# A change to a kernel

A Trainium2 kernel in raw Bass. Each change is traced through the code before it is run; then its result is given, and at the end why.

## The inputs

From the reference program:

~~~python
kernel_name = 'mk_gnn_ffn_d1_gnn_r32_4f9da9'
~~~

The reference program's inputs, by name, type and shape:

~~~text
x: float32 [3125, 256]
src: int32 [53125]
dst: int32 [53125]
L0_gnn_W_self: float32 [256, 256]
L0_gnn_W_neigh: float32 [256, 256]
L0_gnn_b: float32 [256]
L0_ffn_gate_w: float32 [256, 16]
L0_ffn_gate_b: float32 [16]
L0_ffn_w1: float32 [16, 256, 512]
L0_ffn_b1: float32 [16, 512]
L0_ffn_w2: float32 [16, 512, 256]
L0_ffn_b2: float32 [16, 256]
L0_ffn_gamma: float32 [256]
L0_ffn_beta: float32 [256]
~~~

## The kernel

This version passes the check below. Parts that the changes do not touch are left out, as marked.

~~~python
import concourse.bass as bass
from concourse import mybir
from contextlib import ExitStack
N = 3125
D = 256
E = 53125
NEXP = 16
F = 512
EPS = 1e-5
P = 128
KC = D // P
FC = F // P
BT = 125
NB = N // BT
NG = 5
EW = E // BT
GD = 5
NGRP = N // GD
NSEG = 5
BG = BT // GD
QT = 4
NQ = NSEG * P // QT
# ... lines 23 to 29 stand in the diff
UNMATCHED = NSEG * P * P - E
DIV = 4195.0
DIV_BITS = 19
HS = 2 * D + 2
AGGW = N + P
WSS = 16.0
WS1 = 16.0
WS2 = 64.0
NITEM = NEXP + (2 * N - NEXP) // P
SKIP = 1 << 20
ARENA = 8176
# ... lines 41 to 46 stand in the diff
STATS_BEFORE = {2: 2, 9: 3, 15: 4}
WINDOWS_BEFORE = 8
TURN_WINDOWS_BEFORE = 12
TAIL = [2, 4, 6, 6, 4, 3]
TAIL_AT = [sum(TAIL[:q]) for q in range(len(TAIL) + 1)]
NT = len(TAIL)
PIECES = [(b, min(b + 2, TAIL_AT[q + 1])) for q in range(NT) for b in range(TAIL_AT[q], TAIL_AT[q + 1], 2)]
GK = NEXP + 1
PSPLIT = 112
def build(nc, x, src, dst, w_self, w_neigh, gnn_b, gate_w, gate_b, w1, b1, w2, b2, gamma, beta, out):
# ... lines 57 to 61 left out
    with ctx:
        def sb(name, shape, dt=f32):
            return ctx.enter_context(nc.sbuf_tensor(name, shape, dt))
        def sem(name):
            return ctx.enter_context(nc.semaphore(name))
# ... lines 67 to 71 left out
        W1 = sb("W1", [P, NEXP, 2, KC, F], f16)
        W2 = sb("W2", [P, NEXP, 2, FC, D], f16)
        AGG = sb("AGG", [P, KC + 1, AGGW])
# ... lines 75 to 81 left out
        mhalf = sb("mhalf", [P, 8])
# ... lines 83 to 87 left out
        gw = sb("gw", [P, KC, NEXP])
        gb_b = sb("gb_b", [BT, NEXP])
        beta_b = sb("beta_b", [BT, D])
# ... lines 91 to 103 left out
        rstds = sb("rstds", [BT, NB])
# ... lines 105 to 107 left out
        def part(words):
            a = at[0]
            at[0] += words
            assert at[0] <= ARENA, at[0]
            return arena[:, a:a + words]
        w1_f = W1[:, :, :, :, :].rearrange("p e s c f -> p (e s c f)").bitcast(f32)
        w2_f = W2[:, :, :, :, :].rearrange("p e s c f -> p (e s c f)").bitcast(f32)
        agg_f = AGG[:, :, :].rearrange("p k c -> p (k c)")
        LASTW = (NEXP - 1) * KC * F
        X = w2_f[0:BT, 0:NB * D].rearrange("p (b d) -> p b d", d=D)
        H = w2_f[0:BT, NB * D:2 * NB * D].rearrange("p (b d) -> p b d", d=D)
        assert 2 * NB * D <= LASTW
        pro = [0]
        def scratch(words):
            a = pro[0]
            pro[0] += words
            assert pro[0] <= LASTW, pro[0]
# ... lines 125 to 137 left out
        below = [scratch((EW + 1) // 2).bitcast(f16)[:, 0:EW] for _ in range(NSEG)]
# ... lines 139 to 150 left out
        wsnf = scratch(KC * 2 * D).rearrange("p (k d) -> p k d", k=KC)
        wsn = scratch(2 * KC * 2 * D // 2).bitcast(f16).rearrange("p (a k d) -> p a k d", a=2, k=KC)
        brow_f = scratch(2 * D)[0:33, :]
        brow = scratch(D)[0:33, :].bitcast(f16)
        bias_one = scratch(64)[0:33, :].bitcast(f16)[:, 0:BT]
        b1rows = scratch(P)[0:NEXP * FC, :]
        hT = [scratch(2 * KC * P // 2).bitcast(f16).rearrange("p (a k t) -> p a k t", a=2, k=KC) for _ in range(4)]
        stats0 = scratch(NB * 6)[0:BT, :].rearrange("p (b s) -> p b s", s=6)
        mv0 = scratch(NB * 2)[0:BT, :].rearrange("p (b s) -> p b s", s=2)
        rstd0, nmr0, *tmp0 = [scratch(NB)[0:BT, :] for _ in range(4)]
        iota_f = scratch(P)
        lower_f = scratch(BT)[0:BT, :]
        fb_node = scratch(FBT)[0:BT, :].bitcast(i32)
        fb_acc = scratch(D + 1)[0:BT, :]
        fb_deg = scratch(2)[0:BT, :]
        fb_f = w2_f[0:BT, NB * D:NB * D + FBT * (D + P // 2)]
        fb_msg = [fb_f[:, u * D:(u + 1) * D].bitcast(f16) for u in range(FBT)]
        fb_sel = [fb_f[:, FBT * D + u * P // 2:FBT * D + (u + 1) * P // 2].bitcast(f16) for u in range(FBT)]
        assert FBT * (D + P // 2) <= NB * D
        AT = [agg_f[:, v * NB * P // 2:(v + 1) * NB * P // 2].bitcast(f16).rearrange("p (h d) -> p h d", d=P) for v in range(2)]
        assert NB * P <= AGGW
        own = agg_f[0:BT, AGGW:AGGW + NB * D].rearrange("p (b d) -> p b d", d=D)
        row_tok = agg_f[0:BT, AGGW:AGGW + NB * D].bitcast(f16).rearrange("p (b v k c) -> p b v k c", v=2, k=2, c=P)[:, :, 0, :, :]
        row_blk = agg_f[0:BT, AGGW:AGGW + NB * D].bitcast(f16).rearrange("p (b v k c) -> p b v k c", v=2, k=2, c=P)[:, :, 1, :, :]
        HW = part(NB * HS // 2).bitcast(f16).rearrange("p (b w) -> p b w", w=HS)
        edges = part(NQ * QT).bitcast(f16).rearrange("p (q h u) -> p q h u", h=2, u=QT)
        xx = part(2 * D).rearrange("p (a d) -> p a d", d=D)
# ... lines 178 to 186 stand in the diff
        rowi2 = part(2)[0:BT, :].bitcast(i32)
        block1 = part(NB)[0:BT, :]
# ... lines 189 to 206 stand in the diff
        at_e = part(BK * NEXP)[0:BT, :].rearrange("p (b k e) -> p b k e", k=2, e=NEXP)
        eq = part(BK * NITEM // 2)[0:BT, :].bitcast(f16).rearrange("p (j i) -> p j i", i=NITEM)
        itemf = part(BK)[0:BT, :]
        tile_of = part(BK)[0:BT, :].bitcast(i32)
        cnt, ntile, pincl, tile0, upto, scr = [part(NEXP) for _ in range(6)]
        cnti = part(NEXP).bitcast(i32)
        slot_id = part(NITEM)
# ... lines 214 to 218 left out
        xT = part(2 * 2 * KC * P // 2).bitcast(f16).rearrange("p (s a k t) -> p s a k t", s=2, a=2, k=KC)
# ... lines 220 to 222 left out
        hl = part(2 * F // 2).bitcast(f16).rearrange("p (s t) -> p s t", t=F)
        yo = part(4 * D).rearrange("p (s d) -> p s d", d=D)
        WPLACE = 2 * KC * F + 4 * FC * D
        agg_w = agg_f[:, AFTER_GT:AFTER_GT + WPLACE].bitcast(f16)
        w1e = agg_w[:, 0:4 * KC * F].rearrange("p (s a k f) -> p s a k f", s=2, a=2, k=KC)
        w2e = agg_w[:, 4 * KC * F:2 * WPLACE].rearrange("p (s a c d) -> p s a c d", s=4, a=2, c=FC)
        at[0] = 0
        part(4 * D + 4 * P + 2 * FC + 2 * F + 2 * F + 4 * D)
        wstg3 = arena[:, at[0]:at[0] + KC * F]
        wstg4 = agg_f[:, 0:KC * F]
# ... lines 233 to 239 left out
        assert AFTER_GT + WPLACE + D <= (KC + 1) * AGGW
# ... lines 241 to 244 left out
        Z = w2_f[:, 0:NB * 2 * D].rearrange("p (b k d) -> p b k d", k=2, d=D)
# ... lines 246 to 254 left out
        mv3 = [part(TM * 2)[0:BT, :].rearrange("p (b s) -> p b s", s=2) for _ in range(2)]
        rstd3 = [part(TM)[0:BT, :] for _ in range(2)]
        tmp3 = [part(TM)[0:BT, :] for _ in range(2)]
        last_tmp = part(2 * TM)[0:BT, :]
        def xb(lo, hi):
            if hi <= TAIL_AT[2]:
                return XB_EARLY[0:BT, lo:hi, :]
            if hi <= TAIL_AT[4]:
                return XB_MID[0:BT, lo - TAIL_AT[2]:hi - TAIL_AT[2], :]
            return XB_LATE[0:BT, lo - TAIL_AT[4]:hi - TAIL_AT[4], :]
        PS = ctx.enter_context(nc.psum_tensor("PS", [P, 8, 512], f32))
# ... lines 266 to 269 left out
        p_hT = [PS[:, v, 0:KC * P].rearrange("p (k t) -> p k t", t=P)[:, :, 0:BT] for v in range(2)]
        p_hw = [PS[0:BT, 2 + v, :] for v in range(4)]
# ... lines 272 to 276 left out
        p_xT = PS[:, 6, 0:KC * P].rearrange("p (k t) -> p k t", t=P)
# ... lines 278 to 280 left out
        p_xT2 = PS[:, 0, 0:KC * P].rearrange("p (k t) -> p k t", t=P)
# ... lines 282 to 286 left out
        p_x16 = [PS[:, s, 0:256].bitcast(f16).rearrange("p (a k t) -> p a k t", a=2, k=KC) for s in range(2)]
# ... lines 288 to 309 left out
        x_loaded = [sem(f"x_loaded{c}") for c in range(NPRO)]
        x_stats = sem("x_stats")
        rsqrt_steps = sem("rsqrt_steps")
# ... lines 313 to 317 left out
        hw_summed = sem("hw_summed")
# ... lines 319 to 324 left out
        fb_gathered = [sem(f"fb_gathered{u}") for u in range(FBT)]
# ... lines 326 to 329 left out
        fb_moved = sem("fb_moved")
        bounds_made = sem("bounds_made")
        dve_step = sem("dve_step")
        waits_passed = sem("waits_passed")
        loop_open = sem("loop_open")
        oh_ready = sem("oh_ready")
# ... lines 336 to 348 stand in the diff
        xt_lo = sem("xt_lo")
        xx_stored = sem("xx_stored")
        xh_stored = sem("xh_stored")
        xtT_made = sem("xtT_made")
        xtT_copied = sem("xtT_copied")
        logits = sem("logits")
# ... lines 355 to 412 left out
        DMA = 16
        def carry(engine):
            engine.sem_inc(waits_passed, 1)
        def counted_link(engine, signal, base):
            n = [0]
            def link(ins, alone=False):
                n[0] += 1
                ins.then_inc(signal, 1)
                engine.wait_ge(signal, base + n[0])
                if alone:
                    carry(engine)
            return link, n
        def rsqrt(v, link, var, tmp, y, eps=None):
            if eps is None:
                link(v.tensor_scalar(tmp[0], var, EPS, None, ALU.add))
            else:
                link(v.tensor_tensor(tmp[0], var, eps, ALU.add))
            link(v.tensor_scalar(tmp[1].bitcast(i32), tmp[0].bitcast(i32), 1, None, ALU.logical_shift_right))
            link(v.tensor_scalar(y.bitcast(i32), tmp[1].bitcast(i32), -1.0, float(0x5F3759DF), ALU.mult, ALU.add))
            for c in range(3):
                link(v.scalar_tensor_tensor(tmp[1], y, -0.5, y, ALU.mult, ALU.mult))
                link(v.tensor_tensor(tmp[1], tmp[1], tmp[0], ALU.mult))
                link(v.scalar_tensor_tensor(y, tmp[1], 1.5, y, ALU.add, ALU.mult))
        def rsqrt_column(v, link, var, vs, t, y):
            link(v.scalar_tensor_tensor(vs, quads[0:BT, :], var, quads_eps[0:BT, :], ALU.mult, ALU.add))
            link(v.tensor_scalar(t.bitcast(i32), vs[:, 0:1].bitcast(i32), 1, None, ALU.logical_shift_right))
            link(v.tensor_scalar(y.bitcast(i32), t.bitcast(i32), -1.0, float(0x5F3759DF) - 2.0 ** 31, ALU.mult, ALU.add))
            for c in range(3):
                link(v.scalar_tensor_tensor(t, y, vs[:, c:c + 1], y, ALU.mult, ALU.mult))
                link(v.scalar_tensor_tensor(y, t, 3.0, y, ALU.subtract, ALU.mult))
        def run_item(job, n, ahead, m):
            k = n + ahead
            if m is not None:
# ... lines 446 to 448 left out
        def is_last(j):
            return isinstance(j, int) and j == NB - 1
        def is_late(j):
            return isinstance(j, int) and j >= NB - 2
        def in_end(j):
            return isinstance(j, int) and j >= NB - 3
        def xx_of(j):
            return xx2 if is_last(j) else xx
# ... lines 457 to 464 stand in the diff
                bs = slice(PRO_AT[c], PRO_AT[c + 1])
                for ps in HALVES:
                    sp.dma_start(X[ps, bs, :], x_b[ps, bs, :]).then_inc(x_loaded[c], DMA)
            for t, e in ((gw[:, :, :], gate_w.rearrange("(k p) e -> p k e", p=P)),
                         (gb_b[:, :], gate_b.rearrange("(a d) -> a d", a=1).to_broadcast([BT, NEXP])),
                         (beta_b[:, :], beta.rearrange("(a d) -> a d", a=1).to_broadcast([BT, D])),
                         (b1rows, b1.rearrange("e (c f) -> (e c) f", f=P))):
                sp.dma_start(t, e).then_inc(const_loaded, DMA)
            sp.sem_inc(xx_stored, DMA)
            sp.sem_inc(xh_stored, DMA)
            def xx_store(j):
                sp.wait_ge(x1_ready, j + 1)
                sp.dma_start(out[j * BT:(j + 1) * BT, :], xx_of(j)[0:BT, 0, :]).then_inc(xx_stored, DMA)
            def xh_store(j):
# ... lines 479 to 498 stand in the diff
            xx_store(NB - 1)
            xh_store(NB - 1)
            def xb_load(q):
                bs = slice(TAIL_AT[q], TAIL_AT[q + 1])
                for ps in HALVES:
                    sp.dma_start(xb(bs.start, bs.stop)[ps], out_b[ps, bs, :]).then_inc(xb_loaded[q], DMA)
            sp.wait_ge(last_lo, 2)
            sp.wait_ge(x16_made, 4)
            xb_load(0)
            xb_load(1)
            sp.wait_ge(b2_zeroed, 1)
            for g0 in (0, 32, 64):
                sp.dma_start(b2f[g0:g0 + NEXP, :], b2).then_inc(tail_loaded, DMA)
                sp.dma_start(b2f[g0 + NEXP:g0 + GK, :], beta.rearrange("(a d) -> a d", a=1)).then_inc(tail_loaded, DMA)
            sp.dma_start(gamma_b, gamma.rearrange("(a d) -> a d", a=1).to_broadcast([BT, D])).then_inc(tail_loaded, DMA)
            sp.wait_ge(gates_made, 1)
            xb_load(2)
            xb_load(3)
            sp.wait_ge(w2_copied, NITEM)
            for q in range(4, NT):
                xb_load(q)
            for s in range(4):
                sp.wait_ge(yo_out[s], NITEM // 4 * DMA)
            for q in range(NT):
                bs = slice(TAIL_AT[q], TAIL_AT[q + 1])
                for ps in HALVES:
                    sp.dma_start(Z[ps, bs, :, :], z_b[ps, bs, :, :]).then_inc(z_loaded[q], DMA)
            bs = slice(TAIL_AT[NT - 1], NB)
            sp.wait_ge(out_ready, 1)
            for ps in HALVES:
                sp.dma_start(out_b[ps, bs, :], Y[ps, bs, :]).then_inc(last_stored, DMA)
            sp.wait_ge(last_stored, 2 * DMA)
            sp.wait_ge(out_stored, (NT - 1) * 2 * DMA)
        @block.gpsimd
        def _(pool):
# ... lines 534 to 543 left out
            g.memset(bias_one, 1.0).then_inc(consts_made, 1)
            g.memset(mhalf[:, :], -0.5).then_inc(consts_made, 1)
# ... lines 546 to 557 left out
            def node_scales(c):
                bs = slice(PRO_AT[c], PRO_AT[c + 1])
                y, t0, t1 = rstd0[:, bs], tmp0[0][:, bs], tmp0[1][:, bs]
                link, _ = counted_link(pool, rsqrt_steps, 7 * c)
                pool.wait_ge(x_moments, c + 1)
                link(g.tensor_scalar(t0, mv0[:, bs, 1], EPS, None, ALU.add))
                link(g.tensor_tensor(y, t0, mhalf[0:BT, 0:PRO[c]], ALU.pow))
                link(g.tensor_tensor(t1, y, y, ALU.mult))
                link(g.tensor_tensor(t1, t1, t0, ALU.mult))
                link(g.tensor_scalar(t1, t1, -0.5, 1.5, ALU.mult, ALU.add))
                link(g.tensor_tensor(y, y, t1, ALU.mult))
                link(g.tensor_tensor(t1, mv0[:, bs, 0], y, ALU.mult))
                g.tensor_scalar(nmr0[:, bs], t1, -1.0, None, ALU.mult).then_inc(x_stats, 1)
            node_scales(0)
            pool.wait_ge(starts_made, 1)
            for s in range(NSEG):
# ... lines 574 to 580 stand in the diff
            g.memset(HW[:, :, 2 * D:HS], 1.0).then_inc(cleared, 1)
            pool.wait_ge(flag_ready, 1)
            flag = pool.value_load(irregular[0:1, 0:1], min_val=0, max_val=1)
            with pool.If(flag == 1):
                pool.wait_ge(hw_lo, NB)
                pool.wait_ge(h_turned, NB)
                g.dma_start(hw_b, HW[0:BT, :, 0:2 * D]).then_inc(fb_table, DMA)
                g.dma_start(srow, src.rearrange("(p c) -> p c", c=EW)).then_inc(fb_rows, DMA)
                pool.wait_ge(fb_table, DMA)
                with pool.Fori(0, NB) as w:
                    with pool.Fori(0, FB_ROUNDS) as r:
                        pool.wait_ge(fb_staged, FB_ROUNDS * w + r + 1)
                        carry(pool)
                        for u in range(FBT):
                            g.indirect_dma_start(fb_msg[u], None, hw_tab[:, :],
                                                 bass.IndirectOffsetOnAxis(ap=fb_node[:, u:u + 1], axis=0)
                                                 ).then_inc(fb_gathered[u], DMA)
                pool.wait_ge(fb_ended, 1)
            def fetch(n):
                pool.wait_ge(x16_copied, n + 1)
                g.indirect_dma_start(xsr[:, n % 4, :].bitcast(f16), None, xh_tab[:, :],
                                     bass.IndirectOffsetOnAxis(ap=tok_of[:, n:n + 1], axis=0)).then_inc(xs_in[n % 4], DMA)
            def send(n):
# ... lines 604 to 611 stand in the diff
                g.tensor_tensor(xh[0:BT, 1, :], xt, xh[0:BT, 0, :], ALU.subtract).then_inc(xt_lo, 1)
            pool.wait_ge(tok_of_made, 1)
            pool.wait_ge(xx_stored, (NB + 1) * DMA)
            pool.wait_ge(xh_stored, (NB + 1) * DMA)
            for n in range(FETCH_AHEAD):
                fetch(n)
            g.memset(b2f, 0.0).then_inc(b2_zeroed, 1)
# ... lines 619 to 624 left out
            def row_scales(q):
                s, n = q % 2, TAIL[q]
                y, t0, t1 = rstd3[s][:, 0:n], tmp3[0][:, 0:n], tmp3[1][:, 0:n]
                link, _ = counted_link(pool, scale_steps, 5 * q)
# ... lines 629 to 632 left out
                link(g.tensor_tensor(y, t0, mhalf[0:BT, 0:n], ALU.pow))
# ... lines 634 to 649 left out
        def _(act):
# ... lines 651 to 662 left out
            a.activation(wsn[:, 0, :, :], wsnf, ACT.Copy, scale=WSS).then_inc(wsn_hi, 1)
            for k in range(NB + 3):
                b = k
                if b < NB:
                    if b in PRO_AT:
                        act.wait_ge(x_stats, PRO_AT.index(b) + 1)
                    a.activation(H[:, b, :], X[:, b, :], ACT.Identity, bias=nmr0[:, b:b + 1], scale=rstd0[:, b:b + 1]).then_inc(h_made, 1)
                b = k - 1
                if 0 <= b < NB:
                    act.wait_ge(h_turned, b + 1)
                    if b >= 4:
                        act.wait_ge(hw_summed, b - 3)
                    a.activation(hT[b % 4][:, 0, :, 0:BT], p_hT[b % 2], ACT.Copy).then_inc(hT_hi, 1)
                if b == TURN_WINDOWS_BEFORE + 1:
                    act.wait_ge(edges_turned, 1)
                    for h in range(2):
                        a.activation(edges[:, :, h, :], p_edges[h].rearrange("p (q u) -> p q u", u=QT), ACT.Copy).then_inc(edges_out, 1)
                    a.activation(b1T[:, :], p_b1, ACT.Copy).then_inc(b1_out, 1)
                b = k - 3
                if 0 <= b < NB:
                    act.wait_ge(hw_summed, b + 1)
                    a.activation(HW[0:BT, b, 0:D], p_hw[b % 4][:, D:2 * D], ACT.Copy).then_inc(hw_hi, 1)
            def A_evict(j, s):
                if j >= NB:
                    return
                n = min(QT, BG - QT * s)
                act.wait_ge(tiles_done, BG * j + QT * s + n)
                if j >= 2 and s == 0:
# ... lines 691 to 696 stand in the diff
                a.activation(xh[0:BT, 0, :], xx_of(j)[0:BT, 1, :], ACT.Copy).then_inc(xt_hi, 1)
            def xtT_out(j):
                act.wait_ge(xtT_made, j + 2)
                to, of = (xtT2, p_xT2) if is_last(j) else (xtT, p_xT)
                a.activation(to, of[:, :, 0:BT], ACT.Copy).then_inc(xtT_copied, 1)
# ... lines 702 to 729 stand in the diff
                act.wait_ge(last_loaded, 2 * DMA)
                a.activation(w[:, NEXP - 1, 0, :, :].rearrange("p k f -> p (k f)"), src_f, ACT.Copy, scale=scale).then_inc(last_hi, 1)
            act.wait_ge(delta, 1)
            a.activation(ratio[:, :], ratio[:, :], ACT.Exp).then_inc(ratio_made, 1)
            def x_out(s, m):
                n = 4 * m + s
                act.wait_ge(x16_made, n + 1)
                act.wait_ge(l1_done, n + 1)
                a.activation(xT[:, s % 2, :, :, :], p_x16[s % 2], ACT.Copy).then_inc(x16_copied, 1)
            def relu(s, m):
# ... lines 740 to 743 left out
                for c in range(FC):
                    ins = a.activation(hr[:, s % 2, c * P:(c + 1) * P], p_h[s % 2][:, c * P:(c + 1) * P], ACT.Relu,
                                       bias=b1e[:, s % 2, c:c + 1], scale=1.0 / WS1)
                ins.then_inc(relu_done, 1)
            def high(s, m):
# ... lines 749 to 751 left out
                a.activation(hh[:, s % 2, :], hr[:, s % 2, :], ACT.Copy).then_inc(hi_split, 1)
            def weigh(s, m):
# ... lines 754 to 757 left out
                a.activation(yo[:, s, :], p_y[s % 2], ACT.Copy).then_inc(yo_ready, 1)
# ... lines 759 to 766 left out
            for n in range(-3, NITEM):
                act_step(n)
                if n == 9:
                    act.wait_ge(gates_made, 1)
                    for c in (0, 64):
                        a.activation(G3[:, :, c:c + GK], gates, ACT.Copy).then_inc(g3_hi, 1)
            for lo in range(0, NB, 8):
                hi = min(lo + 8, NB)
                act.wait_ge(gT_made, lo // 8 + 1)
                a.activation(gT[:, lo:hi, 0:BT], p_gT[:, lo:hi, 0:BT], ACT.Copy).then_inc(gT_copied, 1)
            act.wait_ge(w1_copied, NITEM)
            for lo, hi in PIECES:
                for b in range(lo, hi):
                    ins = a.activation(diag_r[:, b, :], ident[0:BT, 0:BT], ACT.Copy, scale=ratio[:, b:b + 1])
                ins.then_inc(diag_r_made, 1)
            for q in range(NT - 1):
                act.wait_ge(scales_made, q + 1)
                act.wait_ge(centred, q + 1)
                for b in range(TAIL_AT[q], TAIL_AT[q + 1]):
                    c = b - TAIL_AT[q]
                    ins = a.activation(Y[0:BT, b, :], Z[0:BT, b, 0, :], ACT.Copy, scale=rstd3[q % 2][:, c:c + 1])
                ins.then_inc(normed, 1)
        @block.tensor
        def _(pe):
# ... lines 791 to 797 left out
            def turn_h(b):
                pe.wait_ge(h_made, b + 1)
                if b >= 2:
                    pe.wait_ge(hT_lo, b - 1)
                for k in range(KC):
                    ins = t.transpose(p_hT[b % 2][:, k, :], H[:, b, k * P:(k + 1) * P], ident[0:BT, 0:BT])
                ins.then_inc(h_turned, 1)
            def project(b):
                pe.wait_ge(hT_lo, b + 1)
# ... lines 807 to 817 stand in the diff
                    for s in range(NSEG):
                        t.transpose(p_edges[h][:, s * P:(s + 1) * P], lokey[:, h, s, :], ident16[:, :])
                t.matmul(p_away, n_away16, ones16[:, 0:1], start=True, stop=True)
                pe.wait_ge(const_loaded, 4 * DMA)
                t.transpose(p_b1, b1rows, ident[0:NEXP * FC, 0:NEXP * FC]).then_inc(edges_turned, 1)
            turn_h(0)
# ... lines 824 to 832 left out
            pe.sem_inc(xtT_made, 1)
# ... lines 834 to 836 left out
            with pe.If(flag == 1):
                with pe.Fori(0, NB) as w:
                    with pe.Fori(0, FB_ROUNDS) as r:
                        pe.wait_ge(fb_sel_made, FB_ROUNDS * w + r + 1)
                        for u in range(FBT):
                            pe.wait_ge(fb_gathered[u], DMA * (FB_ROUNDS * w + r + 1))
                            t.matmul(p_fb[:, 0:D], fb_sel[u], fb_msg[u][:, 0:D], start=(u == 0), stop=False)
                            t.matmul(p_fb[:, 0:D], fb_sel[u], fb_msg[u][:, D:2 * D], start=False, stop=(u == FBT - 1))
                            ins = t.matmul(p_fb_deg, fb_sel[u], ones16[0:BT, 0:1], start=(u == 0), stop=(u == FBT - 1))
                        ins.then_inc(fb_summed, 1)
            def build_quad(j, s):
# ... lines 848 to 850 left out
                for g in range(QT * s, min(QT * s + QT, BG)):
                    n = BG * j + g
                    q, u = divmod(n, QT)
# ... lines 854 to 869 left out
            def place(j):
                pe.wait_ge(ohs_made, j + 1)
                pe.wait_ge(cum_made, j + 1)
                t.matmul(p_pos, lower16[:, :], ohs[is_last(j)][:, :], start=True, stop=False)
                t.matmul(p_pos, ones16[0:BT, 0:BT], cum[:, :], start=False, stop=True).then_inc(pos_made, 1)
            def turn_xt(j):
                pe.wait_ge(xt_made, j + 1)
                to = p_xT2 if is_last(j) else p_xT
                for k in range(KC):
                    ins = t.transpose(to[:, k, 0:BT], xx_of(j)[0:BT, 1, k * P:(k + 1) * P], ident[0:BT, 0:BT])
                ins.then_inc(xtT_made, 1)
            def gate(j):
                pe.wait_ge(xtT_copied, j + 1)
                if is_last(j):
                    for k in range(KC):
                        ins = t.matmul(p_lg2, xtT2[:, k, :], gw[:, k, :], start=(k == 0), stop=(k == KC - 1))
                else:
                    pe.wait_ge(logits_out, j + 1)
                    pe.wait_ge(cum_made, j + 1)
                    for k in range(KC):
                        ins = t.matmul(p_lg, xtT[:, k, :], gw[:, k, :], start=(k == 0), stop=(k == KC - 1))
# ... lines 891 to 896 left out
            for i in range(NB):
                for s in range(BQ):
# ... lines 899 to 901 left out
                    if s == 2 and i >= 2:
                        place(i - 2)
# ... lines 904 to 907 left out
            place(NB - 2)
            turn_xt(NB - 1)
            gate(NB - 1)
            place(NB - 1)
# ... lines 912 to 916 left out
            for c in range(NG):
                pe.wait_ge(eq_made, c + 1)
                for j in range(c * CH, (c + 1) * CH):
                    b, k = divmod(j, 2)
# ... lines 921 to 923 left out
            def turn_tok(s, m):
# ... lines 925 to 927 left out
                v = xsr[:, s, :].bitcast(f16).rearrange("p (a k h) -> p a k h", a=2, k=KC)
                for h in range(2):
                    for k in range(KC):
                        ins = t.transpose(p_x16[s % 2][:, h, k, :], v[:, h, k, :], ident16[:, :])
                ins.then_inc(x16_made, 1)
            def up(s, m):
# ... lines 934 to 937 left out
                for c in range(FC):
                    terms = [(wa, xa, k) for wa, xa in ((0, 0), (0, 1), (1, 0)) for k in range(KC)]
                    for y, (wa, xa, k) in enumerate(terms):
                        ins = t.matmul(p_h[s % 2][:, c * P:(c + 1) * P], w1e[:, s % 2, wa, k, c * P:(c + 1) * P],
                                       xT[:, s % 2, xa, k, :], start=(y == 0), stop=(y == len(terms) - 1))
                ins.then_inc(l1_done, 1)
            def down(s, m):
# ... lines 945 to 948 left out
                terms = [(h, wa, c) for h, wa in ((hh, 0), (hh, 1), (hl, 0)) for c in range(FC)]
                for y, (h, wa, c) in enumerate(terms):
                    ins = t.matmul(p_y[s % 2], h[:, s % 2, c * P:(c + 1) * P], w2e[:, s, wa, c, :],
                                   start=(y == 0), stop=(y == len(terms) - 1))
# ... lines 953 to 967 left out
            for lo in range(0, NB, 8):
                for b in range(lo, min(lo + 8, NB)):
# ... lines 970 to 973 left out
            CHUNK_OF = [max(q for q in range(NT) if TAIL_AT[q] <= lo) for lo, hi in PIECES]
            AHEAD = 6
            def residual(i):
                lo, hi = PIECES[i]
                pe.wait_ge(diag_made, i + 1)
                pe.wait_ge(gT_copied, -(-NB // 8) if i >= 4 else min(-(-hi // 8), -(-NB // 8)))
# ... lines 980 to 982 left out
                for b in range(lo, hi):
                    p = p_sum[i % 8][:, b - lo, :]
                    t.matmul(p, diag[:, b, :], xb(lo, hi)[:, b - lo, :], start=(b == lo), stop=False)
                    t.matmul(p, gT[:, b, 0:BT], b2s, start=False, stop=False)
            def second_expert(i):
                lo, hi = PIECES[i]
                pe.wait_ge(diag_r_made, i + 1)
                pe.wait_ge(z_loaded[CHUNK_OF[i]], 2 * DMA)
                for b in range(lo, hi):
                    ins = t.matmul(p_sum[i % 8][:, b - lo, :], diag_r[:, b, :], Z[0:BT, b, 1, :], start=False, stop=(b == hi - 1))
# ... lines 993 to 1000 left out
        def _(dve):
            v = nc.vector
            link, n0 = counted_link(dve, dve_step, 0)
# ... lines 1004 to 1006 left out
            for c in range(3):
                v.memset(quads[:, c:c + 1], 64.0 / 4 ** c)
                v.memset(quads_eps[:, c:c + 1], 64.0 / 4 ** c * EPS)
            def x_moments_of(c):
# ... lines 1011 to 1014 left out
                for b in range(PRO_AT[c], PRO_AT[c + 1]):
                    ins = v.bn_aggr(mv0[:, b, :], stats0[:, b, :])
# ... lines 1017 to 1032 left out
            def window_keys():
                dve.wait_ge(win_loaded, 2 * NSEG * DMA)
                v.tensor_scalar(blk, swin, DIV, None, ALU.mult)
                link(v.tensor_tensor(local, dwin, bound.unsqueeze(2).to_broadcast([P, NSEG, P]), ALU.subtract))
# ... lines 1037 to 1044 left out
            def hT_low(b):
                dve.wait_ge(hT_hi, b + 1)
                v.tensor_tensor(hT[b % 4][:, 1, :, 0:BT], p_hT[b % 2], hT[b % 4][:, 0, :, 0:BT], ALU.subtract).then_inc(hT_lo, 1)
            def own_row(b):
                dve.wait_ge(hw_hi, b + 1)
                v.scalar_tensor_tensor(own[:, b, :], p_hw[b % 4][:, 0:D], 1.0 / WSS, X[:, b, :], ALU.mult, ALU.add).then_inc(own_made, 1)
            def hw_low(b):
                v.tensor_tensor(HW[0:BT, b, D:2 * D], p_hw[b % 4][:, D:2 * D], HW[0:BT, b, 0:D], ALU.subtract).then_inc(hw_lo, 1)
# ... lines 1053 to 1057 left out
            v.scalar_tensor_tensor(wsn[:, 1, :, :], wsnf, WSS, wsn[:, 0, :, :], ALU.mult, ALU.subtract).then_inc(wsn_made, 1)
            link(v.tensor_scalar(brow, brow_f, WSS, None, ALU.mult))
            v.scalar_tensor_tensor(brow[32:33, :], brow_f[32:33, :], WSS, brow[32:33, :], ALU.mult, ALU.subtract).then_inc(brow_made, 1)
# ... lines 1061 to 1076 left out
            with dve.If(flag == 1):
# ... lines 1078 to 1082 left out
                with dve.Fori(0, NB) as w:
# ... lines 1084 to 1088 left out
                    with dve.Fori(0, FB_ROUNDS) as r:
                        dve.wait_ge(fb_added, FB_ROUNDS * w + r + 1)
                        carry(dve)
                        v.tensor_copy(fb_node, srow[:, bass.ds(FBT * r, FBT)]).then_inc(fb_staged, 1)
                        for u in range(FBT):
                            ins = v.tensor_scalar(fb_sel[u], iota16[0:BT, :], dfar[:, bass.ds(FBT * r + u, 1)], None, ALU.is_equal)
# ... lines 1095 to 1113 left out
            dve.sem_inc(loop_open, 1)
            def onehots(q):
                if q >= ORING:
                    dve.wait_ge(tiles_done, QT * (q - ORING + 1))
                v.tensor_tensor(oh[q % ORING][:, :, :, :], table[:, :, :].unsqueeze(1).to_broadcast([P, 2, P, QT]),
                                edges[:, q, :, :].unsqueeze(2).to_broadcast([P, 2, P, QT]), ALU.is_equal).then_inc(oh_ready, 1)
            def batches_of(j):
                if j >= NB:
                    return []
                first = -(-BG * j // QT)
                return list(range(first, -(-BG * (j + 1) // QT)))
# ... lines 1125 to 1133 stand in the diff
                link(v.tensor_scalar(deg[:, 0:1], p_deg[j % 2], 1.0, WSS, ALU.max, ALU.mult))
                link(v.reciprocal(deg[:, 1:2], deg[:, 0:1]))
                if not is_last(j):
                    dve.wait_ge(xx_stored, DMA * (j + 1))
# ... lines 1138 to 1153 stand in the diff
            def gate_out(j):
                dve.wait_ge(logits, j + 1)
                v.tensor_tensor(lg[:, :], p_lg2 if is_last(j) else p_lg, gb_b[:, :], ALU.add).then_inc(logits_out, 1)
                dve.wait_ge(logits_out, j + 2)
                dve.wait_ge(top_out, 2 * j + 2)
                v.max(m8[:, :], lg[:, :]).then_inc(top_step, 1)
# ... lines 1160 to 1168 left out
            def pick(j):
# ... lines 1170 to 1173 left out
                v.tensor_tensor(ohs[is_last(j)][:, :], o[:, 0, :], o[:, 1, :], ALU.add).then_inc(ohs_made, 1)
            def place_rows(j):
# ... lines 1176 to 1180 left out
                if not is_last(j):
# ... lines 1182 to 1194 left out
            for q in batches_of(0):
                onehots(q)
            for i in range(NB):
                todo = batches_of(i + 1)
                if i >= 2:
                    gate_out(i - 2)
                    pick(i - 2)
                for q in todo[0:2]:
                    onehots(q)
                if i >= 1:
                    x1_norm(i - 1)
# ... lines 1206 to 1221 stand in the diff
            place_rows(NB - 2)
            gate_out(NB - 1)
            pick(NB - 1)
            dve.wait_ge(top_out, 2 * NB + 2)
            v.tensor_tensor(ratio[:, :], val[:, :, 1], val[:, :, 0], ALU.subtract).then_inc(delta, 1)
            place_rows(NB - 1)
# ... lines 1228 to 1234 left out
            link(v.tensor_tensor(tile0, pincl, ntile, ALU.subtract))
# ... lines 1236 to 1251 left out
            for c, (w, src_f, scale) in enumerate(((W1, wstg4, WS1), (W2, wstg3, WS2))):
                dve.wait_ge(last_hi, c + 1)
                whl = w[:, NEXP - 1, :, :, :].rearrange("p a k f -> p a (k f)")
                v.scalar_tensor_tensor(whl[:, 1, :], src_f, scale, whl[:, 0, :], ALU.mult, ALU.subtract).then_inc(last_lo, 1)
# ... lines 1256 to 1264 left out
            def gate_rows(part):
                if part == 0:
                    dve.wait_ge(ratio_made, 1)
                    dve.wait_ge(g3_zeroed, 1)
                    v.tensor_scalar(pairs[:, :, 0, :], ohf[:, :, 0, :], WS2, None, ALU.mult)
                    link(v.tensor_scalar(epsr[:, :], ratio[:, :], 1.0, WS2, ALU.add, ALU.mult))
                if part == 1:
                    link(v.scalar_tensor_tensor(pairs[:, :, 1, :], ohf[:, :, 1, :], WS2, ratio[:, :].unsqueeze(2).to_broadcast([BT, NB, NEXP]),
# ... lines 1273 to 1275 left out
                if part == 3:
                    link(v.tensor_tensor(rstds[:, :], rstds[:, :], epsr[:, :], ALU.mult))
                    v.tensor_scalar(gates[:, :, NEXP], rstds[:, :], -1.0, None, ALU.mult)
                    v.scalar_tensor_tensor(epsr[:, :], epsr[:, :], EPS, epsr[:, :], ALU.mult, ALU.mult).then_inc(gates_made, 1)
            def gate_low():
                dve.wait_ge(g3_hi, 2)
                v.tensor_tensor(G3[:, :, 32:32 + GK], gates, G3[:, :, 0:GK], ALU.subtract).then_inc(g3_made, 1)
            def load_w(s, m):
# ... lines 1284 to 1286 left out
                v.tensor_copy(w1e[:, s % 2, :, :, :].rearrange("p a k f -> p (a k f)"),
                              W1[:, bass.ds(e, 1), :, :, :].rearrange("p e a k f -> p (e a k f)")).then_inc(w1_copied, 1)
# ... lines 1289 to 1292 left out
                v.tensor_copy(w2e[:, s, :, :, :].rearrange("p a c d -> p (a c d)"),
                              W2[:, bass.ds(e, 1), :, :, :].rearrange("p e a c d -> p (e a c d)")).then_inc(w2_copied, 1)
            def split(s, m):
                n = 4 * m + s
                dve.wait_ge(hi_split, n + 1)
                v.tensor_tensor(hl[:, s % 2, :], hr[:, s % 2, :], hh[:, s % 2, :], ALU.subtract).then_inc(h_split, 1)
            dve.wait_ge(last_lo, 2)
            dve.wait_ge(w_lo, NPIECE)
# ... lines 1301 to 1313 left out
            v.tensor_tensor(b2s[64:96, :], b2f[64:96, :], b2s[64:96, :], ALU.subtract).then_inc(b2_made, 1)
            dve.wait_ge(l2_done, NITEM + 2)
            for lo, hi in PIECES:
                for b in range(lo, hi):
                    ins = v.tensor_scalar(diag[:, b, :], ident[0:BT, 0:BT], rstds[:, b:b + 1], None, ALU.mult)
                ins.then_inc(diag_made, 1)
            i = 0
            for q in range(NT):
# ... lines 1322 to 1324 left out
                for lo, hi in PIECES:
                    if b0 <= lo < b0 + n:
                        dve.wait_ge(p_made, i + 1)
                        zs = Z[0:BT, lo:hi, 0, :]
                        v.tensor_tensor(zs, zs, p_sum[i % 8][:, 0:hi - lo, :], ALU.add).then_inc(summed, 1)
# ... lines 1330 to 1336 left out
                for c in range(n):
                    ins = v.bn_aggr(mv3[s][:, c, :], stats3[0:BT, c, :])
# ... lines 1339 to 1343 left out
                for c in range(n):
                    ins = v.scalar_tensor_tensor(z[:, c, 0, :], z[:, c, 0, :], mv3[s][:, c, 0:1], gamma_b, ALU.subtract, ALU.mult)
# ... lines 1346 to 1367 left out
~~~

## The check

Each version is built for the chip and then run in the instruction-level simulator with its race detector on. The run must end, and the outputs must be finite and agree with the reference within bounds. A version can fail by a data race, a semaphore race, a deadlock, NaN or inf, wrong values, a read of memory that it has not written, or a refusal by the build. The simulator fills memory that was never written with NaN and refuses most reads of bytes that still belong to an earlier tile.

## Change 1, to the kernel above

~~~diff
--- before.py
+++ after.py
@@ -23,7 +23,7 @@
 NBATCH = -(-NGRP // QT)
 BQ = -(-BG // QT)
 ORING = 3
-FBT = 17
+FBT = 5
 FB_ROUNDS = EW // FBT
 FAR = 8192.0
 LOW = 1562
@@ -41,6 +41,7 @@
 NPIECE = 4 * (NEXP - 1)
 PIECE = KC * F // 2
 FETCH_AHEAD = 6
+STAGES = 4
 PRO = [3, 6, 7, 6, 3]
 PRO_AT = [sum(PRO[:c]) for c in range(len(PRO) + 1)]
 NPRO = len(PRO)
@@ -178,9 +179,11 @@
         xh = part(D).bitcast(f16).rearrange("p (a d) -> p a d", d=D)
         xtT = part(KC * BT).rearrange("p (k t) -> p k t", t=BT)
         stats = part(6)[0:BT, :]
-        mv = part(2)[0:BT, :]
+        mv = part(4)[0:BT, :].rearrange("p (v s) -> p v s", s=2)
+        nmr = part(2)[0:BT, :]
+        sc = [part(1)[0:BT, :] for _ in range(2)]
         deg = part(2)[0:BT, :]
-        rstd, *tmp = [stats[:, c:c + 1] for c in range(3)]
+        _, *tmp = [stats[:, c:c + 1] for c in range(3)]
         scaled_var = part(3)[0:BT, :]
         picked = part(2 * NEXP)[0:BT, :].rearrange("p (k e) -> p k e", e=NEXP)
         idx2, pos2, row2 = [part(2)[0:BT, :] for _ in range(3)]
@@ -189,18 +192,27 @@
         xx2 = agg_f[:, NB * P // 2:NB * P // 2 + 2 * D].rearrange("p (a d) -> p a d", d=D)
         xtT2 = agg_f[:, NB * P // 2 + 2 * D:NB * P // 2 + 2 * D + KC * BT].rearrange("p (k t) -> p k t", t=BT)
         oh = [oh_extra] + [w1_f[:, LASTW + v * P * QT:LASTW + (v + 1) * P * QT].bitcast(f16).rearrange("p (h j u) -> p h j u", h=2, u=QT) for v in range(2)]
-        stage = [w2_f[:, LASTW + v * PIECE:LASTW + (v + 1) * PIECE] for v in range(2)]
+        def piece_place(n):
+            e, c = divmod(n, 4)
+            w = W1 if c < 2 else W2
+            return w[:, e, :, :, :].rearrange("p a k f -> p a (k f)")[:, :, (c % 2) * PIECE:(c % 2 + 1) * PIECE]
+        def stage_of(n):
+            later = n + STAGES
+            if later >= NPIECE + 2:
+                later = NPIECE + n % 2
+            if later >= NPIECE:
+                later += 2
+            return piece_place(later).bitcast(f32)
         def weight_piece(n):
             e, c = divmod(n, 4)
-            w, t, scale = (W1, w1, WS1) if c < 2 else (W2, w2, WS2)
-            hl = w[:, e, :, :, :].rearrange("p a k f -> p a (k f)")[:, :, (c % 2) * PIECE:(c % 2 + 1) * PIECE]
+            t, scale = (w1, WS1) if c < 2 else (w2, WS2)
             if c < 2:
-                there = t[e, c * P:(c + 1) * P, :]
-                here = stage[n % 2]
+                there = t[e, c * P:(c + 1) * P, :].rearrange("p (a f) -> p a f", a=2)
             else:
                 there = t[e, (c - 2) * 2 * P:(c - 1) * 2 * P, :].rearrange("(c p) d -> p c d", p=P)
-                here = stage[n % 2].rearrange("p (c d) -> p c d", d=D)
-            return hl, scale, there, here
+            place = piece_place(n)
+            hi, lo = [place[:, a, :].rearrange("p (c d) -> p c d", c=2) for a in range(2)]
+            return hi, lo, scale, there, stage_of(n)
         BK = NB * 2
         CH = BK // NG
         at[0] = 1400
@@ -336,13 +348,16 @@
         tiles_done = sem("tiles_done")
         A_out = sem("A_out")
         agg_done = sem("agg_done")
-        w_loaded = [sem(f"w_loaded{v}") for v in range(2)]
+        w_loaded = [sem(f"w_loaded{v}") for v in range(STAGES)]
         w_hi = sem("w_hi")
         w_lo = sem("w_lo")
         last_loaded = sem("last_loaded")
         last_hi = sem("last_hi")
         last_lo = sem("last_lo")
         x1_made = sem("x1_made")
+        mv_made = sem("mv_made")
+        x1_scaled = sem("x1_scaled")
+        late_scaled = sem("late_scaled")
         xt_made = sem("xt_made")
         x1_ready = sem("x1_ready")
         xt_hi = sem("xt_hi")
@@ -457,8 +472,8 @@
         block = ctx.enter_context(nc.Block())
         SLOTS = 3
         def slot_piece(i, r):
-            n = SLOTS * i + r
-            return n if n < NPIECE else None
+            n = SLOTS * (i - 1) + r
+            return n if 0 <= n < NPIECE else None
         @block.sync
         def _(sp):
             for c in range(NPRO):
@@ -479,20 +494,23 @@
                 sp.wait_ge(xt_lo, j + 1)
                 sp.dma_start(xh_tab[j * BT:(j + 1) * BT, :].rearrange("p (a d) -> p a d", a=2), xh[0:BT, :, :]).then_inc(xh_stored, DMA)
             def weight_load(n):
-                if n is None:
+                if n is None or n >= NPIECE:
                     return
-                _, _, there, here = weight_piece(n)
-                if n >= 2:
+                _, _, _, there, here = weight_piece(n)
+                if n >= STAGES:
+                    sp.wait_ge(w_hi, n - STAGES + 1)
+                if n + STAGES >= NPIECE + 2:
                     sp.wait_ge(w_lo, n - 1)
-                sp.dma_start(here, there).then_inc(w_loaded[n % 2], DMA)
-            for i in range(NB):
-                weight_load(slot_piece(i, 0))
-                weight_load(slot_piece(i, 1))
-                if i >= 1:
-                    xx_store(i - 1)
-                weight_load(slot_piece(i, 2))
-                if i >= 1:
-                    xh_store(i - 1)
+                sp.dma_start(here, there).then_inc(w_loaded[n % STAGES], DMA)
+            sp.wait_ge(loop_open, 1)
+            for n in range(STAGES):
+                weight_load(n)
+            for i in range(1, NB):
+                weight_load(STAGES + SLOTS * (i - 1))
+                weight_load(STAGES + SLOTS * (i - 1) + 1)
+                xx_store(i - 1)
+                weight_load(STAGES + SLOTS * (i - 1) + 2)
+                xh_store(i - 1)
             sp.wait_ge(agg_done, NB)
             sp.dma_start(wstg4.rearrange("p (k f) -> p k f", f=F), w1[NEXP - 1, :, :].rearrange("(k p) f -> p k f", p=P)).then_inc(last_loaded, DMA)
             sp.dma_start(wstg3.rearrange("p (c d) -> p c d", d=D), w2[NEXP - 1, :, :].rearrange("(c p) d -> p c d", p=P)).then_inc(last_loaded, DMA)
@@ -574,7 +592,9 @@
                 for win, e in ((dwin, dst), (swin, src)):
                     g.indirect_dma_start(win[:, s, :], None, e.rearrange("(a b) -> a b", b=1),
                                          bass.IndirectOffsetOnAxis(ap=starts[:, s:s + 1], axis=0)).then_inc(win_loaded, DMA)
-            for c in range(1, NPRO):
+                if 1 <= s <= 2:
+                    node_scales(s)
+            for c in range(3, NPRO):
                 node_scales(c)
             for v in range(2):
                 g.memset(AT[v][:, :, BT:P], 0.0).then_inc(cleared, 1)
@@ -604,8 +624,23 @@
                 pool.wait_ge(yo_ready, n + 3)
                 g.indirect_dma_start(z_tab[:, :], bass.IndirectOffsetOnAxis(ap=meta_of[:, n:n + 1], axis=0),
                                      yo[:, n % 4, :], None, bounds_check=2 * N - 1, oob_is_err=False).then_inc(yo_out[n % 4], DMA)
-            for j in (NB - 2, NB - 1):
+            link, _ = counted_link(pool, rsqrt_steps, 7 * NPRO)
+            for j in range(NB):
                 x1, xt = xx_of(j)[0:BT, 0, :], xx_of(j)[0:BT, 1, :]
+                if not is_late(j):
+                    y, m = rstds[:, j:j + 1], mv[:, j % 2, :]
+                    pool.wait_ge(mv_made, j + 1)
+                    link(g.tensor_scalar(sc[0], m[:, 1:2], EPS, None, ALU.add))
+                    link(g.tensor_tensor(y, sc[0], mhalf[0:BT, 0:1], ALU.pow))
+                    link(g.tensor_tensor(sc[1], y, y, ALU.mult))
+                    link(g.tensor_tensor(sc[1], sc[1], sc[0], ALU.mult))
+                    link(g.tensor_scalar(sc[1], sc[1], -0.5, 1.5, ALU.mult, ALU.add))
+                    link(g.tensor_tensor(y, y, sc[1], ALU.mult))
+                    link(g.tensor_tensor(sc[1], m[:, 0:1], y, ALU.mult))
+                    g.tensor_scalar(nmr[:, j % 2:j % 2 + 1], sc[1], -1.0, None, ALU.mult).then_inc(x1_scaled, 1)
+                    pool.wait_ge(xt_made, j + 1)
+                    g.tensor_tensor(x1, x1, beta_b[:, :], ALU.add).then_inc(x1_ready, 1)
+                    continue
                 pool.wait_ge(xt_made, j + 1)
                 g.tensor_tensor(x1, x1, beta_b[:, :], ALU.add).then_inc(x1_ready, 1)
                 pool.wait_ge(xt_hi, j + 1)
@@ -691,6 +726,16 @@
                     act.wait_ge(agg_done, j - 1)
                 a.activation(AT[j % 2][:, :, QT * GD * s:QT * GD * s + n * GD].rearrange("p h (g l) -> p h g l", l=GD),
                              p_A[(BQ * j + s) % 4][:, 0:n * BT].rearrange("p (g h l) -> p h g l", h=NB, l=GD), ACT.Copy).then_inc(A_out, 1)
+            def xt_make(j):
+                if is_late(j):
+                    act.wait_ge(late_scaled, j - NB + 3)
+                else:
+                    act.wait_ge(x1_scaled, j + 1)
+                if not is_last(j):
+                    act.wait_ge(xtT_made, j + 1)
+                    act.wait_ge(xt_lo, j)
+                a.activation(xx_of(j)[0:BT, 1, :], xx_of(j)[0:BT, 0, :], ACT.Identity, bias=nmr[:, j % 2:j % 2 + 1],
+                             scale=rstds[:, j:j + 1]).then_inc(xt_made, 1)
             def xt_high(j):
                 act.wait_ge(xt_made, j + 1)
                 act.wait_ge(xh_stored, DMA * (j + 1))
@@ -702,28 +747,32 @@
             def weight_high(n):
                 if n is None:
                     return
-                hl, scale, _, _ = weight_piece(n)
-                act.wait_ge(w_loaded[n % 2], DMA * (n // 2 + 1))
-                a.activation(hl[:, 0, :], stage[n % 2], ACT.Copy, scale=scale).then_inc(w_hi, 1)
+                hi, _, scale, _, stage = weight_piece(n)
+                act.wait_ge(w_loaded[n % STAGES], DMA * (n // STAGES + 1))
+                if n >= STAGES:
+                    act.wait_ge(w_lo, n - STAGES + 1)
+                a.activation(hi, stage, ACT.Copy, scale=scale).then_inc(w_hi, 1)
             act.wait_ge(cleared, 3)
             for s in range(BQ):
                 A_evict(0, s)
             act.wait_ge(loop_open, 1)
             for i in range(NB):
+                weight_high(slot_piece(i, 0))
                 A_evict(i + 1, 0)
                 A_evict(i + 1, 1)
-                weight_high(slot_piece(i, 0))
                 A_evict(i + 1, 2)
+                weight_high(slot_piece(i, 1))
                 A_evict(i + 1, 3)
                 if i >= 1:
+                    xt_make(i - 1)
                     xt_high(i - 1)
-                weight_high(slot_piece(i, 1))
                 A_evict(i + 1, 4)
+                weight_high(slot_piece(i, 2))
                 if i >= 1:
                     xtT_out(i - 1)
                 A_evict(i + 1, 5)
-                weight_high(slot_piece(i, 2))
                 A_evict(i + 1, 6)
+            xt_make(NB - 1)
             xt_high(NB - 1)
             xtT_out(NB - 1)
             for c, (w, src_f, scale) in enumerate(((W1, wstg4, WS1), (W2, wstg3, WS2))):
@@ -807,11 +856,10 @@
                 if b >= 4:
                     pe.wait_ge(own_made, b - 3)
                     pe.wait_ge(hw_lo, b - 3)
-                t.matmul(p_hw[b % 4], bias_one, brow, start=True, stop=False)
-                terms = [(ha, wa, k) for ha, wa in ((0, 0), (1, 0), (0, 1)) for k in range(KC)]
+                terms = [(ha, wa, k) for ha, wa in ((0, 0), (0, 1), (1, 0)) for k in range(KC)]
                 for y, (ha, wa, k) in enumerate(terms):
-                    ins = t.matmul(p_hw[b % 4], hT[b % 4][:, ha, k, 0:BT], wsn[:, wa, k, :], start=False, stop=(y == len(terms) - 1))
-                ins.then_inc(hw_summed, 1)
+                    t.matmul(p_hw[b % 4], hT[b % 4][:, ha, k, 0:BT], wsn[:, wa, k, :], start=(y == 0), stop=False)
+                t.matmul(p_hw[b % 4][:, 0:D], bias_one, brow[:, 0:D], start=False, stop=True).then_inc(hw_summed, 1)
             def turn_windows():
                 pe.wait_ge(edges_made, 1)
                 for h in range(2):
@@ -1125,9 +1173,9 @@
             def weight_low(n):
                 if n is None:
                     return
-                hl, scale, _, _ = weight_piece(n)
+                hi, lo, scale, _, stage = weight_piece(n)
                 dve.wait_ge(w_hi, n + 1)
-                v.scalar_tensor_tensor(hl[:, 1, :], stage[n % 2], scale, hl[:, 0, :], ALU.mult, ALU.subtract).then_inc(w_lo, 1)
+                v.scalar_tensor_tensor(lo, stage, scale, hi, ALU.mult, ALU.subtract).then_inc(w_lo, 1)
             def x1_norm(j):
                 x1, xt = xx_of(j)[0:BT, 0, :], xx_of(j)[0:BT, 1, :]
                 dve.wait_ge(agg_done, j + 1)
@@ -1138,16 +1186,14 @@
                 v.scalar_tensor_tensor(x1, p_x1[j % 2], deg[:, 1:2], own[:, j, :], ALU.mult, ALU.add).then_inc(x1_made, 1)
                 dve.wait_ge(x1_made, j + 1)
                 link(v.bn_stats(stats, x1))
-                link(v.bn_aggr(mv, stats))
-                rsqrt_column(v, link, mv[:, 1:2], scaled_var, tmp[0], rstd)
-                if not is_last(j):
-                    dve.wait_ge(xtT_made, j + 1)
-                    dve.wait_ge(xt_lo, j)
-                v.tensor_scalar(xt, x1, mv[:, 0:1], rstd, ALU.subtract, ALU.mult).then_inc(xt_made, 1)
-                link(v.tensor_copy(rstds[:, j:j + 1], rstd))
-                if not is_late(j):
-                    dve.wait_ge(xt_made, j + 1)
-                    v.tensor_tensor(x1, x1, beta_b[:, :], ALU.add).then_inc(x1_ready, 1)
+                if j >= 2 and not is_late(j):
+                    dve.wait_ge(x1_scaled, j - 1)
+                v.bn_aggr(mv[:, j % 2, :], stats).then_inc(mv_made, 1)
+                if is_late(j):
+                    dve.wait_ge(mv_made, j + 1)
+                    dve.wait_ge(x1_scaled, j - 1 if j - 1 < NB - 2 else NB - 2)
+                    rsqrt_column(v, link, mv[:, j % 2, 1:2], scaled_var, tmp[0], rstds[:, j:j + 1])
+                    v.scalar_tensor_tensor(nmr[:, j % 2:j % 2 + 1], mv[:, j % 2, 0:1], -1.0, rstds[:, j:j + 1], ALU.mult, ALU.mult).then_inc(late_scaled, 1)
             def xt_low(j):
                 dve.wait_ge(xt_hi, j + 1)
                 v.tensor_tensor(xh[0:BT, 1, :], xx_of(j)[0:BT, 1, :], xh[0:BT, 0, :], ALU.subtract).then_inc(xt_lo, 1)
@@ -1206,16 +1252,18 @@
                 weight_low(slot_piece(i, 0))
                 for q in todo[2:4]:
                     onehots(q)
+                weight_low(slot_piece(i, 1))
+                for q in todo[4:5]:
+                    onehots(q)
                 if i >= 2:
                     place_rows(i - 2)
-                for q in todo[4:5]:
+                for q in todo[5:6]:
                     onehots(q)
-                weight_low(slot_piece(i, 1))
+                weight_low(slot_piece(i, 2))
                 if i >= 1 and not is_late(i - 1):
                     xt_low(i - 1)
-                for q in todo[5:]:
+                for q in todo[6:]:
                     onehots(q)
-                weight_low(slot_piece(i, 2))
             gate_out(NB - 2)
             pick(NB - 2)
             x1_norm(NB - 1)
~~~

### Trace

1. The diff, in order.
- `FBT` 17→5. `STAGES = 4` is added.
- `mv` becomes [BT,2,2]. `nmr` and `sc` are new arena columns. `rstd` is dropped.
- The `stage` buffers go. `stage_of(n)` stages piece n in the home of piece n+4 in W1/W2. `weight_piece` returns hi, lo and stage.
- `w_loaded` has 4 semaphores. `mv_made`, `x1_scaled` and `late_scaled` are new.
- `slot_piece` is shifted by one block.
- SP: loads open on `loop_open`, and the load order and waits change.
- Pool: node scales interleave with window gathers. Pool takes the x1 scales and the beta add for every block.
- ACT: `xt_make`, a new wait in `weight_high`, a new order.
- PE: `project` adds the bias last and only over `0:D`.
- DVE: `weight_low`, `x1_norm` and loop order.

2. `FBT`: EW = 53125/125 = 425, and 425/5 = 85 rounds exactly. fb buffers need 5*(256+64) = 1600 words ≤ 6400. This closes.

3. Staging shapes. PIECE = 512. A place is [P,2,512] f16, and its f32 view is [P,2,256]. `hi` and `lo` are [P,2,256]. `there` is [128,2,256] in both branches. NPIECE = 60. n=0 stages in place 4 and n=55 in place 59. n=56 gives 60→62 and n=57 gives 61→63. n=58 gives 62→60→62 and n=59 gives 63→61→63. Places 62 and 63 are W2 of expert 15, clear of the `oh` rings in W1 of expert 15.

4. Can a hi write destroy a stage still being read? `weight_high(n)` writes place(n), the stage of n-4, and first does `act.wait_ge(w_lo, n - STAGES + 1)`. At n=4 that is w_lo 1, so piece 0 has been read. At n=30 it is 27, pieces 0..26. `weight_low(n)` follows `w_hi` n+1. Ordered.

5. Do the four `w_loaded` semaphores stay unambiguous? Load n waits `w_hi` n-3, so piece n-4 has been consumed before the same semaphore is raised again. For pairs sharing a stage, load 58 waits w_lo 57 (piece 56 read) and load 59 waits w_lo 58 (piece 57 read). The data is protected; whether those waits can be met depends on order.

6. `project`: the first term has start=True over all 512 columns, and the bias accumulates on columns 0:256. The Trainium skill's PSUM page says a matmul without `first_mm` adds where the bit is set, so the self half gets its bias. The right half loses whatever `brow[:, D:2D]` held; how `brow_f` is filled is left out. With the self bias in columns 0:D feeding `own`, nothing printed contradicts this.

7. Pool scale chain, j=0: DVE `mv_made` 1, Pool seven linked steps, `x1_scaled` 1, ACT `xt_make(0)`, `xt_made` 1, Pool beta add, `x1_ready` 1, SP store. Pool's link base 7*NPRO = 35 follows five node scales of seven links. `mv[:, j % 2]` reuse waits `x1_scaled` j-1. For j=23, `late_scaled` 1; for j=24, 2. `beta_b` is loaded before the PE's `const_loaded` wait, which precedes this work. No race here.

8. Is ACT's order against DVE live on a middle trip? A_evict(i+1,3) needs the batches up to todo[3]. DVE issues todo[2:4] after `weight_low(slot 0)`, whose `weight_high` is ACT's first item. Slot 1's high precedes evict 3. Slot 2's high follows evict 4, which needs todo[4], issued before DVE's `weight_low(slot 2)`. This holds on those lines. PE's place for `turn_xt` is left out.

9. SP order against DVE, by numbers. `slot_piece(i, r)` = 3(i-1)+r is what ACT and DVE process at trip i. SP at trip i loads 4+3(i-1) and the next, then runs `xx_store(i - 1)`. At i=1: loads 4 and 5 need w_hi 1 and 2, pieces 0 and 1, both highs of trip 1. At i=10: loads 31 and 32 need w_hi 28 and 29, pieces 27 and 28, slots 0 and 1 of trip 10. These can be met before the store.

10. Last loads, SP trip i=19: the first load is 4+54 = 58. It needs w_hi 55 and w_lo 57. Piece 56 is slot 2 of trip 19. DVE reaches it after `x1_norm(18)`, which waits `xx_stored` 16*19 = 304. The initial increment plus stores 0..17 gives 16+288 = 304. ACT's `xt_high(18)` needs `xh_stored` 304, likewise supplied. Load 56 was issued at SP trip 18. So load 58 can proceed.

11. The second load of trip 19 is 59. Since 59+4 = 63 ≥ 62, SP does `sp.wait_ge(w_lo, n - 1)`, that is w_lo ≥ 58, pieces 0..57. Piece 57 = 3*(20-1)+0, so DVE runs `weight_low(57)` at trip 20, slot 0. Before it in the same DVE stream stands `x1_norm(19)`.

12. `x1_norm(19)` is not last, so it runs `dve.wait_ge(xx_stored, DMA * (j + 1))` = 320. That needs stores 0..18. Store 18 is `xx_store(i - 1)` at SP trip 19, behind `weight_load(59)` in SP's own stream. Does any other line supply the count? Only `sp.sem_inc(xx_stored, DMA)` (16) and `xx_store` raise it, so it stops at 304. Only `weight_low` raises `w_lo`, so it stops at 57. SP waits for 58 behind DVE, and DVE waits for 320 behind SP. The cycle depends on no timing.

13. The finding from steps 11 and 12 is certain on every schedule: SP stops before storing block 18 and DVE stops at block 19. Staging, scales and `project` show no earlier certain fault. The forecast is that the run stops with SP, DVE and then the other engines waiting.

Verdict before the run: it deadlocks (chance of passing: 3 in 100).

### Result

The version deadlocked.

~~~text
DeadlockException: Deadlock detected!
simulate(): machine quiescent with 38 timeline(s) still parked — deadlock:
  core 0 I-11679: parked on SemWait { wait: SyncWait { sync_type: semaphore, id: 173, ant_name: Some("xx_stored"), wait_mode: sem_ge_imm, wait_value: Some(320), wait_reg: None }, receive_overhead_ns: 7 }
  core 0 I-2385: parked on SemWait { wait: SyncWait { sync_type: semaphore, id: 153, ant_name: Some("tiles_done"), wait_mode: sem_ge_imm, wait_value: Some(537), wait_reg: None }, receive_overhead_ns: 8 }
  core 0 I-258: parked on SemWait { wait: SyncWait { sync_type: semaphore, id: 161, ant_name: Some("w_lo"), wait_mode: sem_ge_imm, wait_value: Some(58), wait_reg: None }, receive_overhead_ns: 0 }
  core 0 I-6235: parked on SemWait { wait: SyncWait { sync_type: semaphore, id: 152, ant_name: Some("oh_ready"), wait_mode: sem_ge_imm, wait_value: Some(135), wait_reg: None }, receive_overhead_ns: 29 }
[cut]
~~~

## Trying a fix

Steps 11 and 12 found this fault. The SP line waits for `w_lo` 58, which load 59 needs before `xx_store(18)`; the DVE line waits for `xx_stored` 320, which needs that store. The `tiles_done` 537 and `oh_ready` 135 waits follow from DVE's stop. The store has to precede load 59.

~~~diff
--- before.py
+++ after.py
@@ -508,6 +508,6 @@
             for i in range(1, NB):
                 weight_load(STAGES + SLOTS * (i - 1))
+                xx_store(i - 1)
                 weight_load(STAGES + SLOTS * (i - 1) + 1)
-                xx_store(i - 1)
                 weight_load(STAGES + SLOTS * (i - 1) + 2)
                 xh_store(i - 1)
~~~

With store 18 ahead of load 59, `x1_norm(19)` gets 320, DVE reaches `weight_low(57)` and supplies `w_lo` 58. ACT's `weight_high(57)` opens trip 20, before `xt_high(19)` needs `xh_store(18)`. The moved load of trip i is first used in slot 2 of trip i+1, so no store waits for it. No count or place changes. The remaining risk is a fault hidden behind trip 20, in the late blocks or left-out lines. Chance of passing: 83 in 100.

The patched version passed the check.

The pass confirms the reordered loads; the patched version was not run on a chip. The patch cures the cycle, but in every trip the second load now waits behind `x1_ready`, though only load 59 needed it, which gives up early issue. "no store waits for it" is false: `weight_low(slot_piece(i, 2))` stands before `xt_low(i - 1)`, so `xh_store(i)` in trip i+1 depends on the moved load, by then already issued.

## Why change 1 failed

The rule comes from the code: each engine's stream stops at an unmet wait, so a wait may not stand ahead of a store that its own increment needs. Before the change, load 59 also waited for `w_lo` 58, but it was slot 2 of SP trip 19, after `xx_store(18)`, and DVE handled piece 57 in that same trip. A chip would hang too; the Trainium skill's page on debugging hangs lists unsatisfiable semaphore waits as a cause.

The trace in hindsight. The forecast was right, and by the real cause. Steps 11 and 12 decided it, and the message prints both values that they named. Step 10's claim that load 58 proceeds is borne out, since SP is parked on 58 and not on 57. Step 1 is false if its "for every block" covers the scales: for blocks 23 and 24 DVE makes them with `rsqrt_column`, and only the beta add is Pool's in every block. Step 7 is inexact for the last two blocks: in `x1_norm(23)` and `x1_norm(24)` the `bn_aggr` write of `mv` stands before the wait on `x1_scaled`. What orders it is the wait for `xx_stored` 384 in `x1_norm(23)`, since store 22 needs `x1_ready` 23, which Pool raises after `x1_scaled` 23. Step 6 rested on the left-out filling of `brow_f`, and step 8 left the place of `turn_xt` open. The patched version ran to the end with outputs within bounds, so neither brought a fault there.

To carry over. When a prefetching load gains a wait on a consumer's counter or moves in its stream, find the trip that makes the required increment, for the last loads too, and check that nothing it depends on, on that engine or through another, needs a store or other work queued behind the load.
